# A change to a kernel

A Trainium2 kernel in raw Bass. Each change is traced through the code before it is run; then its result is given, and at the end why.

## The inputs

From the reference program:

~~~python
kernel_name = 'mk_adaln_ffn_d2_seqx_r8_c5d1bc'
~~~

The reference program's inputs, by name, type and shape:

~~~text
x: float32 [64, 32, 512]
cond_128: float32 [64, 128]
fside_S_0: float32 [32]
L0_cond_W0: float32 [128, 128]
L0_cond_b0: float32 [128]
L0_cond_W1: float32 [128, 128]
L0_cond_b1: float32 [128]
L0_cond_W2: float32 [128, 8]
L0_cond_b2: float32 [8]
L0_cond_weight: float32 [8, 32, 32, 1]
L0_cond_bias_k: float32 [8, 32]
L0_ffn_gate_w: float32 [8, 512]
L0_ffn_base_w: float32 [512, 512]
L0_ffn_base_b: float32 [512]
L0_ffn_lora_A: float32 [8, 16, 512]
L0_ffn_lora_B: float32 [8, 512, 16]
L1_cond_weight: float32 [32, 8, 9]
L1_cond_c_weight: float32 [32, 128]
L1_ffn_router_w: float32 [4, 512]
L1_ffn_A: float32 [4, 16, 512]
L1_ffn_B: float32 [4, 512, 16]
~~~

## The kernel

This version passes the check below. Parts that the changes do not touch are left out, as marked.

~~~python
from contextlib import ExitStack
import concourse.bass as bass
from concourse import mybir
F32 = mybir.dt.float32
F32R = mybir.dt.float32r
ALU = mybir.AluOpType
ACT = mybir.ActivationFunctionType
AX_X = mybir.AxisListType.X
P = 128
G = 4
TG = 4
C = 32
BT = P // C
D = 512
DC = D // P
NB = 64
TT = G * TG
TOK = TG * P
# ... lines 19 to 24 left out
LG = ER0 + E0
WX = LG + D
HX = LG + P
PJ = ER1 + E1
QE, QO = 5, 4
NE, NO = QE * PJ, QO * PJ
TAPS = QE + QO
KB = 32 + K0
SCALE0 = 32.0 / 16.0
# ... lines 34 to 40 stand in the diff
        def sem(name):
            return ctx.enter_context(nc.semaphore(name))
        ident = sb("ident", [P, P])
        ones = sb("ones", [P, P])
        ones_r = sb("ones_r", [P, P], F32R)
# ... lines 46 to 51 left out
        lgw_s = sb("lgw_s", [P, DC, LG])
        x1T = sb("x1T", [P, 2, DC, TOK])
        x1_flat = x1T[:, :, :, :].rearrange("p a c n -> p a (c n)")
        wT_s = x1_flat[:, 0, :].rearrange("p (c o) -> p c o", c=DC)
        az_s = x1_flat[:, 1, 0:4 * NE].rearrange("p (m h e) -> p m h e", m=2, h=2)
        lbT_s = x1_flat[:, 1, 4 * NE:4 * NE + D]
# ... lines 58 to 81 left out
        attT = sb("attT", [K0, NB])
        mixT = sb("mixT", [P, TT, BT, C])
        mixbias = sb("mixbias", [P, TT])
# ... lines 85 to 91 stand in the diff
        xw_l = sb("xw_l", [P, DC, WX], F32R)
        base_h, base_l = xw_h[:, :, LG:WX], xw_l[:, :, LG:WX]
        lb_h = sb("lb_h", [P, D], F32R)
        lb_l = sb("lb_l", [P, D], F32R)
        sw_h = sb("sw_h", [P, 2, NE], F32R)
        sw_l = sb("sw_l", [P, 2, NE], F32R)
        uw_h = sb("uw_h", [P, 2, NE], F32R)
        uw_l = sb("uw_l", [P, 2, NE], F32R)
        vw_h = sb("vw_h", [P, 2, NO], F32R)
        vw_l = sb("vw_l", [P, 2, NO], F32R)
# ... lines 102 to 105 left out
        xT_s = sb("xT_s", [P, 2, DC, TOK])
        xTh = sb("xTh", [P, DC, TOK], F32R)
        xTl = sb("xTl", [P, DC, TOK], F32R)
        xp = sb("xp", [P, TG, WX])
        lgs, p0 = xp[:, :, 0:LG], xp[:, :, LG:WX]
        lw = sb("lw", [P, TG, ER0])
        lwTh = sb("lwTh", [P, TOK], F32R)
        lwTl = sb("lwTl", [P, TOK], F32R)
        x1Th = sb("x1Th", [P, DC, TOK], F32R)
        x1Tl = sb("x1Tl", [P, DC, TOK], F32R)
# ... lines 116 to 118 left out
        xsh = sb("xsh", [P, 2, TOK], F32R)
        xsl = sb("xsl", [P, 2, TOK], F32R)
        zh = sb("zh", [P, TG, TAPS, PJ], F32R)
        zl = sb("zl", [P, TG, TAPS, PJ], F32R)
# ... lines 123 to 129 stand in the diff
            return (x1Th, x1Tl) if i < G - 1 else (xTh, xTl)
        def sum_parts(i):
            return (xsh, xsl) if i < G - 1 else (xw_h[:, 0:2, 0:TOK], xw_l[:, 0:2, 0:TOK])
        xs_last = xT_s[:, 0, 0:2, :]
# ... lines 134 to 143 left out
        gate0 = gate_tiles(0, E0)
        gate1 = gate_tiles(1, E1)
        ps = ctx.enter_context(nc.psum_tensor("ps", [P, 8, 512], F32))
        Y = (0, 1, 0, 1)
        DLT = (0, 1, 2, 3)
        DLT_LAST = (4, 5, 0, 1)
        XLG = (0, 1)
        LGM = (6, 0)
# ... lines 152 to 158 stand in the diff
        ctx_b = ps[:, 6, NB:2 * NB]
        attb_b = ps[:, 7, 0:TT * K0]
        psum_b = ps[:, 1, 0:PJ]
        def ring(t, k):
            return RING[(3 * t + "SUV".index(k)) % len(RING)]
        def cols(t):
            return slice(t * P, (t + 1) * P)
        def lg_cols(t):
            return slice(t % 2 * LG, (t % 2 + 1) * LG)
        consts, const_step, ident_ok, out_act, place_step, place_ok, warm_ok, zero_ok = (
            sem(n) for n in ("consts", "const_step", "ident_ok", "out_act", "place_step", "place_ok", "warm_ok", "zero_ok"))
# ... lines 170 to 175 stand in the diff
            sem(n) for n in ("h1_mm", "h1_ok", "h2_mm", "h2_ok", "att_mm", "att_max", "att_exp", "att_inv", "att_ok"))
        attb_mm, attT_mm, attT_ok, prod_ok, agg_ok, mix_ok, mixb_mm, mixb_ok, obc_ok, obc_hi, obc_lo = (
            sem(n) for n in ("attb_mm", "attT_mm", "attT_ok", "prod_ok", "agg_ok", "mix_ok",
                             "mixb_mm", "mixb_ok", "obc_ok", "obc_hi", "obc_lo"))
# ... lines 180 to 187 stand in the diff
                             "lgw_hi", "lgw_lo"))
        gate0_step, dif0_ok, ex0_ok, lw_ok, lwT_mm, lwT_hi, lwT_lo = (
            sem(n) for n in ("gate0_step", "dif0_ok", "ex0_ok", "lw_ok", "lwT_mm", "lwT_hi", "lwT_lo"))
        y_mm, x1_ok, x1_hi, x1_lo, xs_ok, xs_hi, xs_lo = (
            sem(n) for n in ("y_mm", "x1_ok", "x1_hi", "x1_lo", "xs_ok", "xs_hi", "xs_lo"))
        s_mm, u_mm, v_mm, s_ok, ze_ok, zo_ok, ze_hi, zo_hi, ze_lo, zo_lo, z_last = (
            sem(n) for n in ("s_mm", "u_mm", "v_mm", "s_ok", "ze_ok", "zo_ok", "ze_hi", "zo_hi", "ze_lo", "zo_lo", "z_last"))
        pj_mm, pj_ok, gate1_step, dif1_ok, ex1_ok, mw_ok, mwT_mm, mwT_hi, mwT_lo, d_mm, out_ok = (
            sem(n) for n in ("pj_mm", "pj_ok", "gate1_step", "dif1_ok", "ex1_ok", "mw_ok",
# ... lines 197 to 209 left out
        def sum_part(i, n):
            hi, lo = sum_parts(i)
            if i < G - 1:
                pair = x1T[:, i % 2, :, cols(n)].rearrange("p (h s) n -> p h s n", s=2)
                return pair[:, :, 0, :], pair[:, :, 1, :], xs[:, n % 2, :, :], hi[:, :, cols(n)], lo[:, :, cols(n)]
# ... lines 215 to 217 left out
        def _(sp):
            def load_xT(g, c):
                sp.dma_start(xT_s[:, g % 2, c, :], xT[g, :, c, :]).then_inc(xT_in[g % 2][c], 16)
            sp.dma_start(early_s[:, :], early).then_inc(in_early, 16)
# ... lines 222 to 234 stand in the diff
                if g + 2 < G:
                    for c in range(DC):
                        sp.wait_ge(x1_ok, DC * g + c + 1)
                        load_xT(g + 2, c)
                if g:
                    for c in range(DC):
                        sp.wait_ge(out_ok, DC * (g - 1) + c + 1)
                        sp.dma_start(out[g - 1, :, c, :], outb[:, c, :]).then_inc(out_done[c], 16)
            for c in range(DC):
                if c % 2:
                    sp.wait_ge(out_act, c // 2 + 1)
                else:
                    sp.wait_ge(out_ok, DC * (G - 1) + c // 2 + 1)
                sp.dma_start(out[G - 1, :, c, :], outb[:, c, :]).then_inc(out_done[c], 16)
            for c in range(DC):
                sp.wait_ge(out_done[c], 16 * G)
        @block.gpsimd
        def _(pool):
            nc.gpsimd.memset(warm[:, :], 0.0).then_inc(warm_ok, 1)
            nc.gpsimd.memset(ident[:, :], 0.0).then_inc(const_step, 1)
            nc.gpsimd.memset(ones_r[:, :].bitcast(F32), 1.0).then_inc(consts, 1)
            pool.wait_ge(const_step, 1)
            nc.gpsimd.affine_select(out=ident[:, :], in_=ident[:, :], compare_op=ALU.not_equal, fill=1.0,
                                    base=0, pattern=[[-1, P]], channel_multiplier=1).then_inc(consts, 1)
            nc.gpsimd.memset(ones[:, :], 1.0).then_inc(consts, 1)
            nc.gpsimd.memset(lower[:, :, :], 1.0).then_inc(const_step, 1)
            pool.wait_ge(const_step, 2)
            nc.gpsimd.affine_select(out=lower[:, :, :], in_=lower[:, :, :], compare_op=ALU.is_gt, fill=0.0,
                                    base=0, pattern=[[1, E0], [-1, E0]], channel_multiplier=0).then_inc(consts, 1)
            nc.gpsimd.memset(mixT[:, :, :, :].rearrange("p t j o -> p (t j o)"), 0.0).then_inc(zero_ok, 1)
            nc.gpsimd.memset(row_b[:, :].bitcast(F32), 0.0).then_inc(zero_ok, 1)
# ... lines 266 to 274 left out
            def context(g):
                nc.gpsimd.tensor_tensor(pj_ctx[:, :, :], pj_sum[:, :].unsqueeze(1).to_broadcast([P, TG, PJ]),
                                        ctxbias[:, TG * g:TG * (g + 1)].unsqueeze(2).to_broadcast([P, TG, PJ]),
                                        ALU.mult).then_inc(pj_ctx_ok, 1)
            def x_low(g, c):
                pool.wait_ge(x_hi, DC * g + c + 1)
                hi, lo = x_parts(g)
                nc.gpsimd.tensor_tensor(lo[:, c, :], xT_s[:, g % 2, c, :], hi[:, c, :].bitcast(F32),
                                        ALU.subtract).then_inc(x_lo, 1)
            def z_low(p, t):
                pool.wait_ge(ze_hi, TG * p + t + 1)
                nc.gpsimd.tensor_tensor(zl[:, t, 0:QE, :].rearrange("p k e -> p (k e)"), zf[:, t % 2, 0:NE],
                                        zh[:, t, 0:QE, :].bitcast(F32).rearrange("p k e -> p (k e)"),
                                        ALU.subtract).then_inc(ze_lo, 1)
                pool.wait_ge(zo_hi, TG * p + t + 1)
                nc.gpsimd.tensor_tensor(zl[:, t, QE:TAPS, :].rearrange("p k e -> p (k e)"), zf[:, t % 2, NE:NE + NO],
                                        zh[:, t, QE:TAPS, :].bitcast(F32).rearrange("p k e -> p (k e)"),
                                        ALU.subtract).then_inc(zo_lo, 1)
            def x1_low(i, n):
                pool.wait_ge(x1_hi, TG * i + n + 1)
                full, hi, lo = x1_part(i, n)
                nc.gpsimd.tensor_tensor(lo, full, hi.bitcast(F32), ALU.subtract).then_inc(x1_lo, 1)
# ... lines 297 to 318 stand in the diff
                                    tap_h[:, :, :].bitcast(F32).rearrange("p k c -> p (k c)"),
                                    ALU.subtract).then_inc(tap_lo, 1)
            pool.wait_ge(b1_hi, 1)
            nc.gpsimd.tensor_tensor(b1_l[:, :], b1T_s, b1_h[:, :].bitcast(F32), ALU.subtract).then_inc(b1_lo, 1)
# ... lines 323 to 325 left out
            for i in range(1, G):
                p, n = i - 1, i + 1
                if n < G:
                    for c in range(DC):
                        x_low(n, c)
                    if i == 1:
                        pool.wait_ge(ctx_ok, 1)
                        pool.wait_ge(pjsum_ok, 1)
# ... lines 334 to 349 left out
        def _(act):
            act.dma_start(wrep_s[:, :, :], wrep).then_inc(in_wrep, 16)
            act.wait_ge(warm_ok, 1)
            nc.scalar.activation(warm[:, :], warm[:, :], ACT.Gelu)
            def x_high(g, c):
                act.wait_ge(xT_in[g % 2][c], 16 * (g // 2 + 1))
                if g > 1 and c == 0:
                    act.wait_ge(p0_mm, TG * g)
                nc.scalar.activation(x_parts(g)[0][:, c, :], xT_s[:, g % 2, c, :], ACT.Copy).then_inc(x_hi, 1)
            def xl_out(half):
                act.wait_ge(xl_mm, half + 1)
                nc.scalar.activation(lgs[:, 2 * half:2 * half + 2, :],
                                     ps[:, XLG[half], 0:2 * LG].rearrange("p (t e) -> p t e", e=LG),
                                     ACT.Copy).then_inc(xl_ok, 1)
            def xa_out(g, t):
# ... lines 365 to 368 left out
                nc.scalar.activation(xp[:, t, 0:HX], ps[:, P0[t], 0:HX], ACT.Copy).then_inc(xa_ok, 1)
            def p0_out(g, t):
                act.wait_ge(p0_mm, TG * g + t + 1)
                if g == 0:
                    if t == 0:
                        act.wait_ge(agg_ok, 1)
# ... lines 375 to 382 left out
            def z_high(p, t):
# ... lines 384 to 386 left out
                nc.scalar.activation(zh[:, t, 0:QE, :].rearrange("p k e -> p (k e)"), zf[:, t % 2, 0:NE],
                                     ACT.Copy).then_inc(ze_hi, 1)
                act.wait_ge(zo_ok, TG * p + t + 1)
                nc.scalar.activation(zh[:, t, QE:TAPS, :].rearrange("p k e -> p (k e)"), zf[:, t % 2, NE:NE + NO],
                                     ACT.Copy).then_inc(zo_hi, 1)
            def gate_exp(i, g, dif_ok, ex_ok):
                act.wait_ge(dif_ok, i + 1)
                nc.scalar.activation(g["ex"][:, :, :], g["dif"][:, :, :], ACT.Exp).then_inc(ex_ok, 1)
            def lwT_high(i):
                act.wait_ge(lwT_mm, i + 1)
                nc.scalar.activation(lwTh[:, :], ps[:, LWT, :], ACT.Copy).then_inc(lwT_hi, 1)
            def x1_high(i, n):
# ... lines 399 to 406 left out
                nc.scalar.activation(hi, full, ACT.Copy).then_inc(x1_hi, 1)
            def sums_high(i, n):
                act.wait_ge(xs_ok, TG * i + n + 1)
                even, odd, full, hi, lo = sum_part(i, n)
                nc.scalar.activation(hi, full, ACT.Copy).then_inc(xs_hi, 1)
            def mwT_high(p):
                act.wait_ge(mwT_mm, p + 1)
                for a in range(2):
                    nc.scalar.activation(mw_half(mwT, 0, a), mw_half(ps, a, a), ACT.Copy).then_inc(mwT_hi, 1)
            def bias_high(g):
                act.wait_ge(obc_ok, g + 1)
                if g:
                    act.wait_ge(brow_mm, g)
                nc.scalar.activation(row_b[0:K0, :], xs_flat[0:K0, :], ACT.Copy).then_inc(obc_hi, 1)
            def mix_place(g):
                act.wait_ge(agg_ok, MIX_STEPS[g])
                for j in range(BT):
                    rows = slice(j * C, (j + 1) * C)
                    nc.scalar.activation(mixT[rows, TG * g:TG * (g + 1), j, :], agg[rows, TG * g:TG * (g + 1), :],
                                         ACT.Copy).then_inc(mix_ok, 1)
            def base_high(c):
                act.wait_ge(in_base[c], 16)
                nc.scalar.activation(base_h[:, c, :], wT_s[:, c, :], ACT.Copy).then_inc(base_hi, 1)
            act.wait_ge(in_early, 16)
            act.wait_ge(h1_mm, 1)
            nc.scalar.activation(h1T[:, :], ps[:, HID, 0:NB], ACT.Gelu,
                                 bias=early_s[:, A_B0:A_B0 + 1]).then_inc(h1_ok, 1)
            act.wait_ge(h2_mm, 1)
            nc.scalar.activation(h2T[:, :], ps[:, HID, 0:NB], ACT.Gelu,
                                 bias=early_s[:, A_B1:A_B1 + 1]).then_inc(h2_ok, 1)
            act.wait_ge(att_max, 1)
# ... lines 438 to 474 stand in the diff
            act.wait_ge(in_tap, 16)
# ... lines 476 to 481 stand in the diff
                xa_out(1, t)
            bias_high(1)
            act.wait_ge(pjsum_mm, 1)
            nc.scalar.activation(pj_sum[:, :], psum_b, ACT.Copy).then_inc(pjsum_ok, 1)
            for t in range(TG):
                x1_high(0, t)
# ... lines 488 to 498 stand in the diff
                    x_high(n, c)
                for t in range(TG):
                    s_out(p, t)
                    z_high(p, t)
                    x1_high(i, t)
                sums_high(i, 0)
                sums_high(i, 1)
                xa_out(n, 0)
                sums_high(i, 2)
                xa_out(n, 1)
                sums_high(i, 3)
# ... lines 510 to 521 left out
            nc.scalar.activation(ident_r[:, :], ident[:, :], ACT.Copy).then_inc(ident_ok, 1)
# ... lines 523 to 547 left out
            for n, c in enumerate((1, 3)):
                act.wait_ge(d_mm, DC * p + c + 1)
                act.wait_ge(out_done[c], 16 * p)
                nc.scalar.activation(outb[:, c, :], ps[:, DLT_LAST[c], :], ACT.Copy).then_inc(out_act, 1)
        @block.vector
        def _(dve):
            GATE_STEPS = 7
            def gates(i, g, logits, e, scale, step_sem, dif_ok, ex_ok):
# ... lines 556 to 566 left out
                nc.vector.tensor_tensor(g["dif"][:, :, :], logits,
                                        g["top"][:, :].unsqueeze(2).to_broadcast([P, TG, e]),
                                        ALU.subtract).then_inc(dif_ok, 1)
# ... lines 570 to 583 left out
            def mix_sum(step, prod, t0, n):
# ... lines 585 to 588 left out
                nc.vector.reduce_sum(agg[:, t0:t0 + n, :], prod, AX_X).then_inc(agg_ok, 1)
            def mix_half(g, half):
                step = MIX_STEPS[g - 1] + half + 1
                dve.wait_ge(agg_ok, step - 1)
                mix_sum(step, prod_half, TG * g + half * TG // 2, TG // 2)
            def logits(i, t):
                dve.wait_ge(lg_mm, TG * i + 2 * (t // 2) + 2)
                if i == 0:
                    dve.wait_ge(lgsum_ok, 1)
                    dve.wait_ge(mixb_ok, 1)
                nc.vector.scalar_tensor_tensor(out=lgs[:, t, :], in0=lg_sum[:, :], scalar=mixbias[:, TG * i + t:TG * i + t + 1],
                                               in1=ps[:, LGM[t // 2], lg_cols(t)], op0=ALU.mult, op1=ALU.add).then_inc(lg_ok, 1)
            def route0(i):
# ... lines 602 to 605 left out
                nc.vector.tensor_tensor(lw[:, :, :].rearrange("p t (e r) -> p t e r", r=R),
                                        lgs[:, :, 0:ER0].rearrange("p t (e r) -> p t e r", r=R),
                                        gate0["w"][:, :, :].unsqueeze(3).to_broadcast([P, TG, E0, R]),
# ... lines 609 to 615 left out
            def bias_x(i, c):
                dve.wait_ge(brow_mm, i + 1)
                dve.wait_ge(xT_in[i % 2][c], 16 * (i // 2 + 1))
# ... lines 619 to 625 stand in the diff
                dve.wait_ge(y_mm, DC * i + c + 1)
                dve.wait_ge(xb_ok, DC * i + c + 1)
                nc.vector.scalar_tensor_tensor(out=x1T[:, i % 2, c, :], in0=ps[:, Y[c], :],
                                               scalar=side_s[:, S_BB + c:S_BB + c + 1], in1=xT_s[:, i % 2, c, :],
                                               op0=ALU.add, op1=ALU.add).then_inc(x1_ok, 1)
            def z_full(p, t):
# ... lines 632 to 639 left out
                nc.vector.tensor_tensor(zf[:, t % 2, 0:NE], ps[:, ring(t, "U"), 0:NE], s_sb[:, t % 2, :],
                                        ALU.add).then_inc(ze_ok, 1)
                dve.wait_ge(v_mm, TG * p + t + 1)
                nc.vector.tensor_tensor(zf[:, t % 2, NE:NE + NO], ps[:, ring(t, "V"), 0:NO], s_sb[:, t % 2, 0:NO],
                                        ALU.add).then_inc(zo_ok, 1)
            def route1(p):
                dve.wait_ge(pj_mm, p + 1)
                dve.wait_ge(pj_ctx_ok, p + 1)
                nc.vector.tensor_tensor(pj[:, :, :], ps[:, PJB, 0:TG * PJ].rearrange("p (t e) -> p t e", e=PJ),
                                        pj_ctx[:, :, :], ALU.add).then_inc(pj_ok, 1)
# ... lines 650 to 661 left out
            def make_out(p, c):
# ... lines 663 to 665 left out
                nc.vector.tensor_tensor(outb[:, c, :], ps[:, DLT[c], :], x1T[:, p % 2, c, :], ALU.add).then_inc(out_ok, 1)
            def sums(i, n):
# ... lines 668 to 676 left out
                nc.vector.tensor_tensor(full, even, odd, ALU.add).then_inc(xs_ok, 1)
# ... lines 678 to 681 left out
            def x_low(c):
                dve.wait_ge(x_hi, c + 1)
                hi, lo = x_parts(0)
                minus(lo[:, c, :], xT_s[:, 0, c, :], hi[:, c, :]).then_inc(x_lo, 1)
            def base_low(c):
                dve.wait_ge(base_hi, c + 1)
                minus(base_l[:, c, :], wT_s[:, c, :], base_h[:, c, :]).then_inc(base_lo, 1)
# ... lines 689 to 695 left out
            nc.vector.reduce_max(att_m[:, :], ps[0:NB, ATT, 0:K0], AX_X, negate=True).then_inc(att_max, 1)
            dve.wait_ge(att_exp, 1)
            nc.vector.reciprocal(att_r[:, :], att_s[:, :]).then_inc(att_inv, 1)
            dve.wait_ge(att_inv, 1)
            nc.vector.tensor_scalar(att_n[:, :], att_e[:, :], att_r[:, 0:1], None, ALU.mult).then_inc(att_ok, 1)
# ... lines 701 to 715 stand in the diff
                rows = slice(j * C, (j + 1) * C)
                last = nc.vector.tensor_copy(mixbias[rows, :], mixb_b[rows, j:NB:BT])
            last.then_inc(mixb_ok, 1)
            dve.wait_ge(in_side, 16)
            for j in range(BT):
                rows = slice(j * C, (j + 1) * C)
# ... lines 722 to 727 stand in the diff
                logits(0, t)
            dve.wait_ge(consts, 4)
            route0(0)
            bias_low(0)
            dve.wait_ge(lb_hi, 1)
# ... lines 733 to 746 stand in the diff
            dve.wait_ge(agg_ok, MIX_STEPS[G - 1])
            bias_low(1)
            for t in range(TG):
                logits(1, t)
# ... lines 751 to 768 stand in the diff
                    for c in range(DC):
                        make_x1(i, c)
# ... lines 771 to 836 left out
        def _(pe):
            def keep_busy(bank, n):
                for _ in range(n):
                    nc.tensor.matmul(ps[:, bank, 0:2 * P], ones_r[:, :], ones_r[:, :].unsqueeze(1).to_broadcast([P, 2, P]),
                                     start=True, stop=True)
            def hi_lo(dst, stationary, moving, start=True, stop=True):
                n = len(stationary)
                for c in range(n):
                    (sh, sl), (mh, ml) = stationary[c], moving[c]
                    nc.tensor.matmul(dst, sh, mh, start=start and c == 0, stop=False)
                    nc.tensor.matmul(dst, sh, ml, start=False, stop=False)
                    last = nc.tensor.matmul(dst, sl, mh, start=False, stop=stop and c == n - 1)
# ... lines 849 to 863 stand in the diff
                else:
                    pe.wait_ge(xa_ok, TG * (i - 1) + t + 1)
                    if t == 0 and i == 1:
                        pe.wait_ge(xb_ok, DC)
# ... lines 868 to 872 left out
                nc.tensor.matmul(ps[:, LGM[t // 2], lg_cols(t)], mixer(i, t), lgs[:, t, :],
                                 start=True, stop=True).then_inc(lg_mm, 1)
            def x_first(g, t, chunks=range(DC)):
# ... lines 876 to 888 left out
                for c in chunks:
                    pe.wait_ge(x_lo, DC * g + c + 1)
                    last = hi_lo(ps[:, P0[t], 0:HX], [(hi[:, c, cols(t)], lo[:, c, cols(t)])],
                                 [(xw_h[:, c, 0:HX], xw_l[:, c, 0:HX])], start=c == 0, stop=c == DC - 1)
                if chunks[-1] == DC - 1:
                    last.then_inc(xa_mm, 1)
            def x_base(g, t, chunks=range(DC)):
                first = HX if g else LG
                hi, lo = x_parts(g)
                for c in chunks:
                    if g == 0:
                        pe.wait_ge(x_lo, c + 1)
                        pe.wait_ge(base_lo, c + 1)
                    elif c == 0:
                        pe.wait_ge(xa_ok, TG * (g - 1) + t + 1)
                    last = hi_lo(ps[:, P0[t], 0:WX - first], [(hi[:, c, cols(t)], lo[:, c, cols(t)])],
                                 [(xw_h[:, c, first:WX], xw_l[:, c, first:WX])], start=c == 0, stop=c == DC - 1)
                if chunks[-1] == DC - 1:
                    last.then_inc(p0_mm, 1)
            def turn_lw(i):
                pe.wait_ge(lw_ok, i + 1)
                for t in range(TG):
                    last = nc.tensor.transpose(ps[:, LWT, cols(t)], lw[:, t, :], ident[:, :])
                last.then_inc(lwT_mm, 1)
            def mix_base(i, c):
                if c >= 2:
                    pe.wait_ge(x1_ok, DC * i + c - 1)
# ... lines 916 to 922 stand in the diff
                    pe.wait_ge(out_ok, DC * (i - 2) + c + 1)
                if i == 1 and c == 1:
                    pe.wait_ge(pjsum_ok, 1)
                for t in range(TG):
                    pe.wait_ge(p0_ok, TG * i + t + 1)
                    nc.tensor.matmul(ps[:, Y[c], cols(t)], p0[:, t, cols(c)], mixer(i, t), start=t == 0, stop=False)
            def bias_row(i):
                pe.wait_ge(obc_lo, i + 1)
                if i == 0:
                    pe.wait_ge(lwT_lo, 1)
                elif i == 1:
                    pe.wait_ge(prod_ok, MIX_STEPS[G - 1])
                else:
                    pe.wait_ge(mwT_lo, 2 * (i - 1))
                nc.tensor.matmul(ps[:, BROW[i], :], ones_r[0:KB, :], row_b[:, :], start=True, stop=True).then_inc(brow_mm, 1)
            def experts0(i, c):
                if c == 0:
                    pe.wait_ge(lwT_lo, i + 1)
                    if i == 0:
                        pe.wait_ge(lb_lo, 1)
# ... lines 943 to 950 left out
            def project(p, t):
# ... lines 952 to 958 left out
                if p == 0 and t == 0:
                    pe.wait_ge(suv_lo, 3)
# ... lines 961 to 966 left out
                hi_lo(ps[:, ring(t, "S"), 0:NE], [(sum_h[:, h, cols(t)], sum_l[:, h, cols(t)]) for h in range(2)],
                      [(sw_h[:, h, :], sw_l[:, h, :]) for h in range(2)]).then_inc(s_mm, 1)
# ... lines 969 to 978 left out
                hi_lo(ps[:, ring(t, "V"), 0:NO],
                      [(x1_h[:, 2 * h + 1, cols(t)], x1_l[:, 2 * h + 1, cols(t)]) for h in range(2)],
                      [(vw_h[:, h, :], vw_l[:, h, :]) for h in range(2)]).then_inc(v_mm, 1)
            def taps(p):
                if p < G - 1:
                    pe.wait_ge(xb_ok, DC * (p + 2))
                else:
                    pe.wait_ge(mwT_lo, 2 * p)
                for ready, odd, ks in ((ze_lo, False, range(QE)), (zo_lo, True, range(QE, TAPS))):
# ... lines 988 to 992 left out
                    last = hi_lo(ps[:, PJB, 0:TG * PJ], [(tap_h[:, k, :], tap_l[:, k, :]) for k in ks],
                                 [(zh[:, :, k, :], zl[:, :, k, :]) for k in ks], start=not odd, stop=odd)
                last.then_inc(pj_mm, 1)
            def turn_mw(p):
                pe.wait_ge(mw_ok, p + 1)
                for q in range(TG // 2):
                    last = nc.tensor.transpose(ps[:, MWT, q * P:(q + 1) * P],
                                               mw[:, 2 * q:2 * q + 2, :].rearrange("p a e -> p (a e)"), ident[:, :])
                last.then_inc(mwT_mm, 1)
            def experts1(p, c):
# ... lines 1003 to 1020 left out
                nc.tensor.matmul(ps[:, bank, :], b1_l[:, cols(c)], mwT[:, :], start=False, stop=True).then_inc(d_mm, 1)
            def place_x1(c):
# ... lines 1023 to 1029 left out
                for part in x1_parts(G - 1):
                    nc.tensor.matmul(ps[:, DLT_LAST[c], :], ident_r[:, :], part[:, c, :],
                                     start=part is x1_parts(G - 1)[0], stop=False)
            pe.wait_ge(consts, 1)
            keep_busy(4, 12)
# ... lines 1035 to 1089 stand in the diff
                    x_first(1, t, (c,))
# ... lines 1091 to 1109 stand in the diff
                for t in range(TG):
                    project(p, t)
                x_first(n, 0)
# ... lines 1113 to 1116 left out
                x_base(n, 0)
# ... lines 1118 to 1150 left out
def kernel(**inputs):
# ... lines 1152 to 1156 left out
    def by_chunk(m):
        return m.reshape(*m.shape[:-1], 2, P, 2).swapaxes(-1, -2)
    def rows_by_chunk(m):
        return by_chunk(m.T).reshape(-1, DC, P).transpose(2, 1, 0)
    xT = by_chunk(a["x"].reshape(G, TOK, D)).transpose(0, 4, 2, 3, 1).reshape(G, P, DC, TOK)
    early = _np.zeros((P, A_N), _np.float32)
    early[:, A_COND:A_COND + NB] = a["cond_128"].T
    early[:, A_W0:A_W0 + P] = a["L0_cond_W0"]
    early[:, A_W1:A_W1 + P] = a["L0_cond_W1"]
    early[:, A_W2:A_W2 + K0] = a["L0_cond_W2"]
    early[:, A_B0] = a["L0_cond_b0"]
    early[:, A_B1] = a["L0_cond_b1"]
    early[0, A_B2:A_B2 + K0] = a["L0_cond_b2"]
    early[0:K0, A_MB:A_MB + P] = _np.tile(a["L0_cond_bias_k"], (1, BT))
    side = _np.zeros((P, S_N), _np.float32)
    side[:, S_CTX:S_CTX + P] = _np.tile(a["L1_cond_c_weight"].T, (1, BT))
    side[:, S_FS] = _np.tile(a["fside_S_0"], BT)
    side[:, S_BB:S_BB + DC] = by_chunk(a["L0_ffn_base_b"]).reshape(DC, P).T
# ... lines 1175 to 1180 stand in the diff
    rows = _np.concatenate([a["L1_ffn_A"].reshape(ER1, D), a["L1_ffn_router_w"]], 0).T
    padded = _np.zeros((D + 16, PJ), _np.float32)
    padded[4:4 + D] = rows
    az = _np.zeros((P, 2, 2, QE, PJ), _np.float32)
    for m in range(2):
        for h in range(2):
            for q in range(QE):
                first = 2 * (P * h + q) + m
                az[:, m, h, q] = padded[first:first + 2 * P:2]
    tapw = _np.zeros((BT, C, TAPS, BT, C), _np.float32)
    conv = a["L1_cond_weight"]
    CI = conv.shape[1]
    for n in range(TAPS):
        k = 2 * n if n < QE else 2 * (n - QE) + 1
        for g in range(C // CI):
            own = slice(g * CI, (g + 1) * CI)
            for j in range(BT):
# ... lines 1198 to 1204 stand in the diff
        args.append(nc.dram_tensor(f"in_{name}_dram", v.shape, _mybir.dt.from_np(v.dtype), kind="ExternalInput").ap())
    args.append(nc.dram_tensor("out_0_dram", (G, P, DC, TOK), F32, kind="ExternalOutput").ap())
    two_layer_mixer(nc, *args)
    r = _run(nc, [arrays], core_ids=[0])
    o = _np.asarray(r.results[0]["out_0_dram"]).reshape(G, P, 2, 2, TOK)
    return o.transpose(0, 4, 2, 1, 3).reshape(NB, C, D)
~~~

## The check

Each version is built for the chip and then run in the instruction-level simulator with its race detector on. The run must end, and the outputs must be finite and agree with the reference within bounds. A version can fail by a data race, a semaphore race, a deadlock, NaN or inf, wrong values, a read of memory that it has not written, or a refusal by the build. The simulator fills memory that was never written with NaN and refuses most reads of bytes that still belong to an earlier tile. The race detector takes semaphore waits and drains, with what follows from them, as order. Queue order serves between TensorE's matmuls and transposes, except in the row-tile case below; on another engine it does not order a compute instruction's write after an earlier compute instruction's read, whatever the distance. It also counts as data races, when nothing orders them, two engines on one PSUM bank and 32-partition quadrant, reads included; two matmuls from different row tiles of one tiling mode into one bank and quadrant; and two Pool instructions in which different Q7 cores both read or both write the same 16 partitions, the cores being counted from each operand's start partition. A wait on an engine's compute instruction covers its earlier compute instructions. Most reads of SBUF or PSUM bytes last written under another tensor's name are refused, padding included.

## Change 1, to the kernel above

~~~diff
--- before.py
+++ after.py
@@ -34,7 +34,7 @@
 SCALE1 = 16.0 / 16.0 ** 0.5
 A_COND, A_W0, A_W1, A_W2, A_B0, A_B1, A_B2, A_MB, A_N = 0, 64, 192, 320, 328, 329, 330, 338, 466
 S_CTX, S_FS, S_BB, S_N = 0, 128, 129, 133
-def two_layer_mixer(nc: bass.Bass, xT, early, wrep, lgw, wT, lbT, az, tapw, b1T, side, out):
+def two_layer_mixer(nc: bass.Bass, xT, early, wrep, lgw, wT, wrow, lbT, az, tapw, b1T, side, out):
     with ExitStack() as ctx:
         def sb(name, shape, dt=F32):
             return ctx.enter_context(nc.sbuf_tensor(name, shape, dt))
@@ -85,7 +85,6 @@
         ctxbias = sb("ctxbias", [P, TT])
         lg_sum = sb("lg_sum", [P, LG])
         pj_sum = sb("pj_sum", [P, PJ])
-        row_w = sb("row_w", [1, D])
         sum_w = sb("sum_w", [P, DC])
         row_b = sb("row_b", [KB, TOK], F32R)
         xw_h = sb("xw_h", [P, DC, WX], F32R)
@@ -123,7 +122,10 @@
         mwT = sb("mwT", [P, TOK], F32R)
         prods = [p0[:, :, 0:C * K0].rearrange("p t (o k) -> p t o k", o=C),
                  x1_flat[:, 0, 0:TG * C * K0].rearrange("p (t o k) -> p t o k", t=TG, o=C)]
-        ud = x1_flat[:, 0, 2 * TOK:2 * TOK + 2 * NO].rearrange("p (h e) -> p h e", h=2)
+        ud = sb("ud", [P, 2, NO])
+        wrow_s = p0
+        lgw_t = lw[:, :, :].rearrange("p t e -> p (t e)")[:, 0:3 * LG].rearrange("p (c e) -> p c e", c=3)
+        az_t = sb("az_t", [P, 3, PJ])
         def x_parts(g):
             return (xTh, xTl) if g else (x1Th, x1Tl)
         def x1_parts(i):
@@ -152,7 +154,7 @@
         P0 = (2, 3, 4, 5)
         LWT, PJB, MWT = 6, 7, 7
         RING = (2, 3, 4, 5)
-        HID, ATT, LGS, BSUM, WSUM = 7, 6, 5, 1, 1
+        HID, ATT, LGS = 7, 6, 1
         BROW = (6, 7, 7, 7)
         attT_b = ps[0:K0, 6, 0:NB]
         mixb_b = ps[:, 6, 0:NB]
@@ -170,6 +172,7 @@
         in_early, in_wrep, in_lgw, in_side, in_lb, in_az, in_tap, in_b1 = (
             sem(f"in_{n}") for n in ("early", "wrep", "lgw", "side", "lb", "az", "tap", "b1"))
         in_base = [sem(f"in_base{c}") for c in range(DC)]
+        in_wrow = [sem(f"in_wrow{c}") for c in range(DC)]
         xT_in = [[sem(f"xT_in{a}{c}") for c in range(DC)] for a in range(2)]
         out_done = [sem(f"out_done{c}") for c in range(DC)]
         h1_mm, h1_ok, h2_mm, h2_ok, att_mm, att_max, att_exp, att_inv, att_ok = (
@@ -180,8 +183,8 @@
         base_hi, base_lo, lb_hi, lb_lo, dif_ok, suv_hi, suv_lo, tap_hi, tap_lo, b1_hi, b1_lo = (
             sem(n) for n in ("base_hi", "base_lo", "lb_hi", "lb_lo", "dif_ok", "suv_hi", "suv_lo",
                              "tap_hi", "tap_lo", "b1_hi", "b1_lo"))
-        lgsum_mm, lgsum_ok, bsum_mm, bsum_ok, wsum_mm, wsum_ok, brow_mm, xb_ok, ctx_mm, ctx_ok, pjsum_mm, pjsum_ok, pj_ctx_ok = (
-            sem(n) for n in ("lgsum_mm", "lgsum_ok", "bsum_mm", "bsum_ok", "wsum_mm", "wsum_ok", "brow_mm", "xb_ok", "ctx_mm", "ctx_ok",
+        lgt_ok, lgsum_mm, lgsum_ok, azt_ok, wsum_ok, brow_mm, xb_ok, ctx_mm, ctx_ok, pjsum_mm, pjsum_ok, pj_ctx_ok = (
+            sem(n) for n in ("lgt_ok", "lgsum_mm", "lgsum_ok", "azt_ok", "wsum_ok", "brow_mm", "xb_ok", "ctx_mm", "ctx_ok",
                              "pjsum_mm", "pjsum_ok", "pj_ctx_ok"))
         x_hi, x_lo, xl_mm, xl_ok, xa_mm, xa_ok, p0_mm, p0_ok, lg_mm, lg_ok, lgw_hi, lgw_lo = (
             sem(n) for n in ("x_hi", "x_lo", "xl_mm", "xl_ok", "xa_mm", "xa_ok", "p0_mm", "p0_ok", "lg_mm", "lg_ok",
@@ -222,13 +225,15 @@
             sp.dma_start(lgw_s[:, :, :], lgw).then_inc(in_lgw, 16)
             for c in range(DC):
                 load_xT(0, c)
+                sp.dma_start(wT_s[:, c, :], wT[:, c, :]).then_inc(in_base[c], 16)
             sp.dma_start(side_s[:, :], side).then_inc(in_side, 16)
-            for c in range(DC):
-                sp.dma_start(wT_s[:, c, :], wT[:, c, :]).then_inc(in_base[c], 16)
             sp.dma_start(az_s, az).then_inc(in_az, 16)
             sp.dma_start(lbT_s, lbT).then_inc(in_lb, 16)
             for c in range(DC):
                 load_xT(1, c)
+            sp.wait_ge(agg_ok, 1)
+            for c in range(DC):
+                sp.dma_start(wrow_s[:, c, :], wrow[:, c, :]).then_inc(in_wrow[c], 16)
             sp.dma_start(tapw_s, tapw).then_inc(in_tap, 16)
             sp.dma_start(b1T_s, b1T).then_inc(in_b1, 16)
             for g in range(G):
@@ -297,22 +302,31 @@
             def shifted_low(n, lo, full, hi):
                 pool.wait_ge(suv_hi, n)
                 nc.gpsimd.tensor_tensor(lo, full, hi.bitcast(F32), ALU.subtract).then_inc(suv_lo, 1)
+            pool.wait_ge(in_lgw, 16)
+            nc.gpsimd.tensor_tensor(lgw_t[:, 0:2, :], lgw_s[:, 0:2, :], lgw_s[:, 2:4, :], ALU.add).then_inc(const_step, 1)
+            pool.wait_ge(const_step, 3)
+            nc.gpsimd.tensor_tensor(lgw_t[:, 2, :], lgw_t[:, 0, :], lgw_t[:, 1, :], ALU.add).then_inc(lgt_ok, 1)
             pool.wait_ge(in_early, 16)
             pool.wait_ge(attT_ok, 1)
             bias_rows(0)
             pool.wait_ge(in_az, 16)
             nc.gpsimd.tensor_tensor(ue[:, :, :], az_s[:, 0, :, :], az_s[:, 1, :, :], ALU.subtract).then_inc(dif_ok, 1)
+            nc.gpsimd.tensor_tensor(az_t[:, 0:2, :], az_s[:, 0, :, 2 * PJ:3 * PJ], az_s[:, 1, :, 2 * PJ:3 * PJ],
+                                    ALU.add).then_inc(const_step, 1)
+            pool.wait_ge(const_step, 4)
+            nc.gpsimd.tensor_tensor(az_t[:, 2, :], az_t[:, 0, :], az_t[:, 1, :], ALU.add).then_inc(azt_ok, 1)
             pool.wait_ge(base_lo, DC)
-            pool.wait_ge(base_hi, DC)
-            nc.gpsimd.tensor_tensor(ud, az_s[:, 0, :, PJ:NE], az_s[:, 1, :, 0:NO], ALU.subtract).then_inc(dif_ok, 1)
+            x_low(1, 0)
+            x_low(1, 1)
+            pool.wait_ge(lb_lo, 1)
+            x_low(1, 2)
+            x_low(1, 3)
+            nc.gpsimd.tensor_tensor(ud[:, :, :], az_s[:, 0, :, PJ:NE], az_s[:, 1, :, 0:NO], ALU.subtract).then_inc(dif_ok, 1)
             shifted_low(1, sw_l[:, :, :], az_s[:, 1, :, :], sw_h[:, :, :])
-            pool.wait_ge(lb_lo, 1)
-            for c in range(DC):
-                x_low(1, c)
             pool.wait_ge(dif_ok, 1)
             shifted_low(2, uw_l[:, :, :], ue[:, :, :], uw_h[:, :, :])
             pool.wait_ge(dif_ok, 2)
-            shifted_low(3, vw_l[:, :, :], ud, vw_h[:, :, :])
+            shifted_low(3, vw_l[:, :, :], ud[:, :, :], vw_h[:, :, :])
             bias_rows(1)
             pool.wait_ge(tap_hi, 1)
             nc.gpsimd.tensor_tensor(tap_l[:, :, :].rearrange("p k c -> p (k c)"), tapw_s,
@@ -438,37 +452,37 @@
             nc.scalar.activation(att_e[:, :], ps[0:NB, ATT, 0:K0], ACT.Exp, bias=att_m[:, :],
                                  accum_out=att_s[:, :]).then_inc(att_exp, 1)
             x_high(0, 0)
-            x_high(0, 1)
+            base_high(0)
             act.wait_ge(attT_mm, 1)
             nc.scalar.activation(attT[:, :], attT_b, ACT.Copy).then_inc(attT_ok, 1)
-            x_high(0, 2)
-            x_high(0, 3)
-            base_high(0)
+            for c in range(1, DC):
+                x_high(0, c)
+                base_high(c)
+            act.wait_ge(zero_ok, 1)
+            mix_place(0)
+            xl_out(0)
+            xl_out(1)
+            nc.scalar.activation(xw_h[:, :, 0:LG], lgw_s[:, :, :], ACT.Copy).then_inc(lgw_hi, 1)
+            act.wait_ge(in_az, 16)
+            nc.scalar.activation(sw_h[:, :, :], az_s[:, 1, :, :], ACT.Copy).then_inc(suv_hi, 1)
+            x_high(1, 0)
+            x_high(1, 1)
             act.wait_ge(lgsum_mm, 1)
             nc.scalar.activation(lg_sum[:, :], ps[:, LGS, 0:LG], ACT.Copy).then_inc(lgsum_ok, 1)
-            base_high(1)
-            xl_out(0)
-            base_high(2)
-            base_high(3)
-            xl_out(1)
-            nc.scalar.activation(xw_h[:, :, 0:LG], lgw_s[:, :, :], ACT.Copy).then_inc(lgw_hi, 1)
-            act.wait_ge(zero_ok, 1)
-            mix_place(0)
-            act.wait_ge(in_az, 16)
-            nc.scalar.activation(sw_h[:, :, :], az_s[:, 1, :, :], ACT.Copy).then_inc(suv_hi, 1)
             act.wait_ge(zero_ok, 2)
             bias_high(0)
+            gate_exp(0, gate0, dif0_ok, ex0_ok)
+            act.wait_ge(in_lb, 16)
+            nc.scalar.activation(lb_h[:, :], lbT_s, ACT.Copy).then_inc(lb_hi, 1)
+            x_high(1, 2)
+            x_high(1, 3)
             act.wait_ge(dif_ok, 1)
             nc.scalar.activation(uw_h[:, :, :], ue[:, :, :], ACT.Copy).then_inc(suv_hi, 1)
-            act.wait_ge(in_lb, 16)
-            nc.scalar.activation(lb_h[:, :], lbT_s, ACT.Copy).then_inc(lb_hi, 1)
-            act.wait_ge(dif_ok, 2)
-            nc.scalar.activation(vw_h[:, :, :], ud, ACT.Copy).then_inc(suv_hi, 1)
-            gate_exp(0, gate0, dif0_ok, ex0_ok)
-            act.wait_ge(bsum_mm, 1)
-            nc.scalar.activation(row_w[:, :], ps[0:1, BSUM, :], ACT.Copy).then_inc(bsum_ok, 1)
             for c in range(DC):
-                x_high(1, c)
+                act.wait_ge(in_wrow[c], 16)
+                nc.scalar.activation(wrow_s[:, c, :], wrow_s[:, c, :], ACT.Copy,
+                                     accum_out=sum_w[:, c:c + 1]).then_inc(wsum_ok, 1)
+            act.wait_ge(wsum_ok, DC)
             for t in range(TG):
                 p0_out(0, t)
             lwT_high(0)
@@ -476,6 +490,8 @@
             nc.scalar.activation(tap_h[:, :, :].rearrange("p k c -> p (k c)"), tapw_s, ACT.Copy).then_inc(tap_hi, 1)
             act.wait_ge(in_b1, 16)
             nc.scalar.activation(b1_h[:, :], b1T_s, ACT.Copy).then_inc(b1_hi, 1)
+            act.wait_ge(dif_ok, 2)
+            nc.scalar.activation(vw_h[:, :, :], ud[:, :, :], ACT.Copy).then_inc(suv_hi, 1)
             for g in range(1, G):
                 mix_place(g)
             for t in range(TG):
@@ -488,11 +504,13 @@
             gate_exp(1, gate0, dif0_ok, ex0_ok)
             p0_out(1, 0)
             p0_out(1, 1)
+            sums_high(0, 0)
+            sums_high(0, 1)
             p0_out(1, 2)
             lwT_high(1)
             p0_out(1, 3)
-            for t in range(TG):
-                sums_high(0, t)
+            sums_high(0, 2)
+            sums_high(0, 3)
             for i in range(1, G - 1):
                 p, n = i - 1, i + 1
                 for c in range(DC):
@@ -619,7 +637,7 @@
                 dve.wait_ge(x_lo, DC * i + c + 1)
                 if i == 0:
                     dve.wait_ge(xl_mm, 2)
-                    dve.wait_ge(wsum_ok, 1)
+                    dve.wait_ge(wsum_ok, DC)
                 nc.vector.scalar_tensor_tensor(out=xT_s[:, i % 2, c, :], in0=ps[:, BROW[i], :], scalar=sum_w[:, c:c + 1],
                                                in1=xT_s[:, i % 2, c, :], op0=ALU.mult, op1=ALU.add).then_inc(xb_ok, 1)
             def make_x1(i, c):
@@ -701,15 +719,13 @@
             nc.vector.scalar_tensor_tensor(out=att_d[:, :, :], in0=att_e[:, :].unsqueeze(1).to_broadcast([NB, TT, K0]),
                                            scalar=att_r[:, 0:1], in1=tile_of[:, :].unsqueeze(2).to_broadcast([NB, TT, K0]),
                                            op0=ALU.mult, op1=ALU.mult).then_inc(att_ok, 1)
-            for c in range(DC):
-                x_low(c)
+            x_low(0)
             base_low(0)
+            x_low(1)
+            base_low(1)
             dve.wait_ge(attb_mm, 1)
             dve.wait_ge(in_wrep, 16)
             mix_sum(1, prods[0], 0, TG)
-            base_low(1)
-            base_low(2)
-            base_low(3)
             dve.wait_ge(mixb_mm, 1)
             dve.wait_ge(ctx_mm, 1)
             for j in range(BT):
@@ -722,6 +738,10 @@
                 last = nc.vector.tensor_scalar(ctxbias[rows, :], ctx_b[rows, j:NB:BT],
                                                side_s[rows, S_FS:S_FS + 1], None, ALU.add)
             last.then_inc(ctx_ok, 1)
+            x_low(2)
+            base_low(2)
+            x_low(3)
+            base_low(3)
             dve.wait_ge(lgw_hi, 1)
             minus(xw_l[:, :, 0:LG], lgw_s[:, :, :], xw_h[:, :, 0:LG]).then_inc(lgw_lo, 1)
             for t in range(TG):
@@ -733,14 +753,11 @@
             minus(lb_l[:, :], lbT_s, lb_h[:, :]).then_inc(lb_lo, 1)
             dve.wait_ge(base_lo, DC)
             mix_sum(2, prods[1], TG, TG)
-            dve.wait_ge(wsum_mm, 1)
-            nc.vector.tensor_copy(sum_w[:, :], ps[:, WSUM, 0:DC]).then_inc(wsum_ok, 1)
             mix_half(2, 0)
             lwT_low(0)
             mix_half(2, 1)
             mix_half(3, 0)
             mix_half(3, 1)
-            dve.wait_ge(suv_lo, 3)
             for c in range(DC):
                 bias_x(0, c)
                 make_x1(0, c)
@@ -751,18 +768,21 @@
             route0(1)
             sums(0, 0)
             sums(0, 1)
+            bias_x(1, 0)
             lwT_low(1)
-            bias_x(1, 0)
             sums_low(0, 0)
             sums(0, 2)
+            bias_x(1, 1)
             sums_low(0, 1)
             sums(0, 3)
             make_x1(1, 0)
             sums_low(0, 2)
             sums_low(0, 3)
-            for c in range(1, DC):
-                bias_x(1, c)
-                make_x1(1, c)
+            make_x1(1, 1)
+            bias_x(1, 2)
+            make_x1(1, 2)
+            bias_x(1, 3)
+            make_x1(1, 3)
             for i in range(1, G - 1):
                 p, n = i - 1, i + 1
                 if i > 1:
@@ -849,15 +869,14 @@
                 return last
             def mixer(i, t):
                 return mixT[:, TG * i + t, :, :].rearrange("p j o -> p (j o)")
-            def x_logits(half, tiles=(0, 1)):
+            def x_logits(c):
                 pe.wait_ge(in_lgw, 16)
-                for t in (2 * half + a for a in tiles):
-                    for c in range(DC):
-                        pe.wait_ge(xT_in[0][c], 16)
-                        last = nc.tensor.matmul(ps[:, XLG[half], lg_cols(t)], xT_s[:, 0, c, cols(t)], lgw_s[:, c, :],
-                                                start=c == 0, stop=c == DC - 1)
-                if tiles[-1]:
-                    last.then_inc(xl_mm, 1)
+                pe.wait_ge(xT_in[0][c], 16)
+                for t in range(TG):
+                    last = nc.tensor.matmul(ps[:, XLG[t // 2], lg_cols(t)], xT_s[:, 0, c, cols(t)], lgw_s[:, c, :],
+                                            start=c + t % 2 == 0, stop=c == DC - 1 and t % 2 == 1)
+                    if c == DC - 1 and t % 2:
+                        last.then_inc(xl_mm, 1)
             def mix_logits(i, t):
                 if i == 0:
                     pe.wait_ge(xl_ok, t // 2 + 1)
@@ -916,7 +935,7 @@
                 elif i < 2:
                     pe.wait_ge(lg_ok, TG * (i + 1))
                     if i == 0:
-                        pe.wait_ge(wsum_ok, 1)
+                        pe.wait_ge(lgsum_ok, 1)
                     else:
                         pe.wait_ge(x1_ok, DC * i)
                 else:
@@ -1035,55 +1054,43 @@
             pe.wait_ge(in_early, 16)
             nc.tensor.matmul(ps[:, HID, 0:NB], early_s[:, A_W0:A_W0 + P], early_s[:, A_COND:A_COND + NB],
                              start=True, stop=True).then_inc(h1_mm, 1)
-            keep_busy(4, 4)
+            keep_busy(4, 2)
             pe.wait_ge(h1_ok, 1)
             nc.tensor.matmul(ps[:, HID, 0:NB], early_s[:, A_W1:A_W1 + P], h1T[:, :], start=True, stop=True).then_inc(h2_mm, 1)
             pe.wait_ge(consts, 3)
             nc.tensor.matmul(ps[0:NB, ATT, 0:K0], ones[0:1, 0:NB], early_s[0:1, A_B2:A_B2 + K0], start=True, stop=False)
-            keep_busy(4, 4)
+            keep_busy(4, 2)
             pe.wait_ge(h2_ok, 1)
             nc.tensor.matmul(ps[0:NB, ATT, 0:K0], h2T[:, :], early_s[:, A_W2:A_W2 + K0], start=False, stop=True).then_inc(att_mm, 1)
-            pe.wait_ge(in_lgw, 16)
-            for c in range(DC):
-                last = nc.tensor.matmul(ps[:, LGS, 0:LG], ones[:, :], lgw_s[:, c, :], start=c == 0, stop=c == DC - 1)
-            last.then_inc(lgsum_mm, 1)
-            keep_busy(4, 2)
-            x_logits(0, (0,))
+            x_logits(0)
             pe.wait_ge(att_ok, 1)
             nc.tensor.transpose(attT_b, att_n[:, :], ident[0:NB, 0:NB]).then_inc(attT_mm, 1)
             pe.wait_ge(place_ok, 1)
             pe.wait_ge(att_ok, 2)
             nc.tensor.matmul(attb_b, place_r[:, :, :].rearrange("b j c -> b (j c)"),
                              att_d[:, :, :].rearrange("b t k -> b (t k)"), start=True, stop=True).then_inc(attb_mm, 1)
-            x_logits(0, (1,))
             x_logits(1)
+            for t in range(TG):
+                x_base(0, t, (0,))
             pe.wait_ge(attT_ok, 1)
             nc.tensor.matmul(mixb_b, early_s[0:K0, A_MB:A_MB + P], attT[:, :], start=True, stop=True).then_inc(mixb_mm, 1)
             pe.wait_ge(in_side, 16)
             nc.tensor.matmul(ctx_b, side_s[:, S_CTX:S_CTX + P], early_s[:, A_COND:A_COND + NB],
                              start=True, stop=True).then_inc(ctx_mm, 1)
-            pe.wait_ge(lgsum_ok, 1)
-            for t in range(TG):
-                x_base(0, t, (0,))
+            x_logits(2)
+            x_logits(3)
             for t in range(TG):
                 x_base(0, t, (1,))
+            pe.wait_ge(xl_ok, 2)
+            pe.wait_ge(lgt_ok, 1)
+            nc.tensor.matmul(ps[:, LGS, 0:LG], ones[:, :], lgw_t[:, 2, :], start=True, stop=True).then_inc(lgsum_mm, 1)
             pe.wait_ge(mixb_ok, 1)
             pe.wait_ge(ctx_ok, 1)
             for t in range(TG):
                 mix_logits(0, t)
-            pe.wait_ge(base_lo, DC)
-            for n, part in enumerate((base_h, base_l)):
-                for c in range(DC):
-                    last = nc.tensor.matmul(ps[:, BSUM, :], ones_r[:, :], part[:, c, :],
-                                            start=n + c == 0, stop=n == 1 and c == DC - 1)
-            last.then_inc(bsum_mm, 1)
             for c in range(2, DC):
                 for t in range(TG):
                     x_base(0, t, (c,))
-            pe.wait_ge(bsum_ok, 1)
-            for c in range(DC):
-                last = nc.tensor.matmul(ps[:, WSUM, c:c + 1], row_w[0:1, cols(c)], ones[0:1, 0:1], start=True, stop=True)
-            last.then_inc(wsum_mm, 1)
             turn_lw(0)
             for c in range(DC):
                 for t in range(TG):
@@ -1091,19 +1098,15 @@
             make_y(0)
             for t in range(TG):
                 mix_logits(1, t)
-            pe.wait_ge(in_az, 16)
+            pe.wait_ge(azt_ok, 1)
             pe.wait_ge(x1_ok, DC)
-            for m in range(2):
-                for h in range(2):
-                    last = nc.tensor.matmul(psum_b, ones[:, :], az_s[:, m, h, 2 * PJ:3 * PJ],
-                                            start=m + h == 0, stop=m + h == 2)
-            last.then_inc(pjsum_mm, 1)
+            nc.tensor.matmul(psum_b, ones[:, :], az_t[:, 2, :], start=True, stop=True).then_inc(pjsum_mm, 1)
             x_base(1, 0)
             x_base(1, 1)
+            bias_row(1)
             x_base(1, 2)
             turn_lw(1)
             x_base(1, 3)
-            bias_row(1)
             for i in range(1, G - 1):
                 p, n = i - 1, i + 1
                 make_y(i)
@@ -1175,6 +1178,7 @@
     wrep = _np.tile(a["L0_cond_weight"][..., 0].transpose(2, 1, 0), (BT, 1, 1))
     lgw = rows_by_chunk(_np.concatenate([a["L0_ffn_lora_A"].reshape(ER0, D), a["L0_ffn_gate_w"]], 0).T)
     wT = rows_by_chunk(by_chunk(a["L0_ffn_base_w"].T).reshape(D, D))
+    wrow = by_chunk(a["L0_ffn_base_w"].T).reshape(D, DC, P).transpose(2, 1, 0)
     lbT = by_chunk(a["L0_ffn_lora_B"].transpose(0, 2, 1)).reshape(ER0, D)
     b1T = by_chunk(a["L1_ffn_B"].transpose(0, 2, 1)).reshape(ER1, D)
     b1T = _np.concatenate([b1T, b1T], 0)
@@ -1198,7 +1202,7 @@
                 tapw[j, own, n, j, own] = conv[own, :, TAPS - 1 - k].T
     arrays, args = {}, []
     nc = _bacc.Bacc("TRN2", target_bir_lowering=False, num_devices=1)
-    for name, v in (("xT", xT), ("early", early), ("wrep", wrep), ("lgw", lgw), ("wT", wT), ("lbT", lbT),
+    for name, v in (("xT", xT), ("early", early), ("wrep", wrep), ("lgw", lgw), ("wT", wT), ("wrow", wrow), ("lbT", lbT),
                     ("az", az.reshape(P, 2, 2, NE)), ("tapw", tapw.reshape(P, TAPS * P)), ("b1T", b1T), ("side", side)):
         v = _np.ascontiguousarray(v)
         arrays[f"in_{name}_dram"] = v
~~~

### Trace

1. The hunks in order.
- Signature and host: new DRAM input `wrow`.
- Buffers: `row_w` goes. `ud` and `az_t` become own tensors; `wrow_s = p0`, and `lgw_t` is a view of `lw`.
- Banks: `LGS` 5→1; `BSUM`, `WSUM` go.
- Semaphores: `in_wrow`, `lgt_ok`, `azt_ok` added; `bsum_*` and `wsum_mm` trimmed; `wsum_ok` now counts to 4.
- SP: `wT` earlier, `wrow` after `agg_ok` 1.
- Pool: two chunk sums; `x_low(1, c)` before `ud`.
- ACT: reordered; four row sums with `accum_out`; `vw_h` later; `sums_high(0, ·)` interleaved.
- DVE: low parts reordered, `suv_lo` wait removed, `bias_x(1, ·)` interleaved.
- PE: `x_logits(c)` by chunk, one `lgsum` and one `psum_b` matmul, earlier `bias_row(1)`, and `mix_base` waits `lgsum_ok`.

2. Host and shapes. `by_chunk(W.T)` reshaped to (D, DC, P) and transposed gives (P, DC, D): entry [p, c, d] is the weight from input d to output (c, p). A sum over d is what the removed ones-matmul plus transpose produced. `wrow_s` is [P, 4, 512], equal in shape. The argument lists agree, with `wrow` between `wT` and `lbT` in both.

3. Does `lgw_t` fit in `lw`? Transposing `lw[:, t, :]` into `lwTh` of 128 partitions indicates ER0 = 128, so `lw` holds 512 columns. With ER0 = E0·R, 3·LG fits whenever R is at least 3; rank 16 in `SCALE0` gives 3·136 = 408. Space: `ud` and `az_t` cost about 44·PJ bytes against 2048 freed, about 1 KiB growth for PJ = 68; the total cannot be formed.

4. `const_step` counts. Printed Pool increments are `ident` 1, `lower` 2, `lgw_t` 3, `az_t` 4, with waits 1, 2, 3, 4 on the same queue, each preceding the next increment. No printed line increments it elsewhere; lines 266 to 274 are unseen. Each second add therefore has its semaphore wait, which the Trainium skill requires between dependent Pool instructions across cores. The sums are (0+2)+(1+3) for `lgw`, and m then h for `az`: both equal the old four-term accumulations.

5. Is `lgw_t` overwritten while PE reads it? The next writer of `lw` is `route0(0)`. DVE first passes `dve.wait_ge(lgsum_ok, 1)` in `logits(0, t)`, and that copy follows `lgsum_mm`. Closed by that wait.

6. Interleaved groups in `x_logits`. Bank 0: c=0, t=0 has `start` true; c=0, t=1 has it false; c=1..3 are all false. The first clears the bank's bits, so t=1 overwrites its own disjoint columns at c=0 and adds afterwards. Bank 1 is alike for t=2, 3. The Trainium skill (PSUM) names this idiom: `first_mm` only on the first matmul in the bank. Between chunks PE writes banks 7, 6 and 2 to 5, never 0 or 1. At c=3, `xl_mm` reaches 1 after t=1 and 2 after t=3, so `xl_out(0)` reads bank 0 while PE is in bank 1.

7. Bank 1 as `LGS`. `pe.wait_ge(xl_ok, 2)` precedes the start matmul, so ACT has finished reading bank 1. The next bank 1 writer is `mix_base(0, 1)`, guarded by `lgsum_ok`. Bank 5 no longer carries `LGS`, so `x_base(0, 3, (0,))` needs no `lgsum_ok`; `keep_busy` in bank 4 is TensorE order.

8. `wrow` into `p0`. `prods[0]` lies in the same bytes. SP waits `agg_ok` 1, raised by the reduction that reads it. ACT waits `in_wrow[c]` at 16, one semaphore per transfer, then copies in place and sums into `sum_w[:, c]`. ACT then waits `wsum_ok` 4 before `p0_out(0, t)` overwrites `p0`, and DVE waits 4 before using `sum_w`. `lgs` is a disjoint column range. ScalarE's accumulator output is used already for `att_s`.

9. Can the SP wait deadlock? `agg_ok` 1 needs `attb_mm`, `in_wrep`, `x_low(0..1)` and `base_low(0..1)`. PE before `attb_mm` needs only `x_logits(0)` and `att_ok`; ACT passes `attT_mm` and reaches `x_high(0, 1)`, `base_high(1)`. All their loads are issued before the SP wait. Then `mix_place(0)`, `xl_out`, `lgw_hi`, `lgsum`, `logits(0)` and `gate_exp(0)` follow one another with no back edge; PE's `x_base(0, t, (0,))` and `(1,)` need only low parts that DVE makes before `mix_sum(1)`.

10. `x_lo` has two producers: DVE for 1 to 4, Pool for 5 to 16. Could Pool's increment stand in for DVE's? Pool first passes `pool.wait_ge(base_lo, DC)`; `base_low(3)` is after `x_low(3)` on DVE. So Pool's increments come after all four. The removed `base_hi` wait follows from `base_lo`.

11. Removed `dve.wait_ge(suv_lo, 3)`. It held back `make_x1(0, c)`, which formerly overwrote `ud` in `x1_flat[:, 0]`; `ud` is now separate. Half 0 holds otherwise `wT_s` and `prods[1]`, covered by `base_lo` and the `agg_ok` waits. What about `az_s` in half 1, overwritten by `make_x1(1, c)` while Pool's `ud` and `sw_l` reads now come after `x_low(1, 3)`? `bias_x(1, c)` waits `brow_mm` 2; `bias_row(1)` waits `obc_lo` 2; `bias_low(1)` needs `bias_high(1)`, which waits `obc_ok` 2 from Pool's `bias_rows(1)`. That stands after `shifted_low(3)` in Pool's program, and a wait covers earlier instructions. `bias_high(1)` likewise covers ACT's `sw_h` read. PE no longer reads `az_s`. Closed by that chain.

12. `suv_hi` order: sw 1, uw 2, vw 3, all ACT. `vw_h` now waits after `tap_h` and `b1_h`, which need only loads. Pool reaches `ud` without waiting on `vw_h`: no cycle.

13. Group 1. DVE runs `sums(0, 0)`, `sums(0, 1)`, then `bias_x(1, 0)`, needing PE's `bias_row(1)`, now before `turn_lw(1)`. Its `obc_lo` 2 comes from `bias_low(1)`, earlier on DVE. ACT's `sums_high(0, 0..1)` before `p0_out(1, 2)` need the sums already issued. `lwT_low(1)` then receives `turn_lw(1)`. PE's `mix_base(1, 2)` waits `x1_ok` 5, from `make_x1(1, 0)`, and c=3 waits 6, from `make_x1(1, 1)`, which no later bias step blocks. `bias_x(1, ·)` reads bank 7; the next printed writer there, `taps(0)`, waits `xb_ok` 8. No cycle or collision.

14. `psum_b`: one matmul after `azt_ok` and `x1_ok` 4, so DVE has finished bank 1; `mix_base(1, 1)` still waits `pjsum_ok`. The aliases in lines 58 to 81 and 102 to 105 are unseen, so `ue`, `tapw_s` and `b1T_s` cannot be placed.

15. Weighing. No fault was found. The riskiest new access is the `wrow` load into `p0` with its in-place sums, closed by `sp.wait_ge(agg_ok, 1)` and `act.wait_ge(wsum_ok, DC)`; next is the `az_s` overwrite without `suv_lo`, closed through `obc_ok` and `brow_mm`. The remaining risk is in unseen aliases and waits. The forecast is that the version passes.

Verdict before the run: it passes the check (chance of passing: 84 in 100).

### Result

The version passed the check. It also gave the right result on a Trainium2 chip.

## Why change 1 passed

A near version failed with a data race:

~~~text
RaceCondition: Single-core race (core 0)
WRITE(xp) without proper synchronization with prior op READ(xp) which is Pool instruction #16, but this WRITE is only synchronized with Pool instructions through #13.
Prior Instruction I-146 :  PL TensorTensor wait:S[const_step]>=3 out=[dt.float32@xp_set+1296:[[2592, 128], [1, 136]]] in=[dt.float32@xp_set:[[2592, 128], [1, 136]], dt.float32@xp_set+648:[[2592, 128], [1, 136]]] op=AluOpType.add  update:S[lgt_ok]++1
Current Instruction I-340 : ACT Activation wait:S[xl_mm]>=1 out=[dt.float32@xp_set:[[2592, 128], [648, 2], [1, 136]]] in=[dt.float32@ps_set:[[4096, 128], [1, 272]], 0, 1, 0] func=ActivationFunctionType.Copy  update:S[xl_ok]++1
~~~

From that version to this one:

~~~diff
--- before.py
+++ after.py
@@ -125,5 +125,5 @@
         ud = sb("ud", [P, 2, NO])
         wrow_s = p0
-        lgw_t = xp[:, 0:3, 0:LG]
+        lgw_t = lw[:, :, :].rearrange("p t e -> p (t e)")[:, 0:3 * LG].rearrange("p (c e) -> p c e", c=3)
         az_t = sb("az_t", [P, 3, PJ])
         def x_parts(g):
~~~

The place where it could most easily have broken is the scratch for the `lgw` sum. Pool writes two partial sums into `lgw_t` and reads them back in the add that raises `lgt_ok`. PE then reads `lgw_t[:, 2, :]`.

In the near version `lgw_t = xp[:, 0:3, 0:LG]` is the memory of `lgs`. `xl_out(0)` writes tiles 0 and 1 of it after only `act.wait_ge(xl_mm, half + 1)`. Nothing in that wait follows Pool's add. The message names the pair: Pool I-146 reads `xp` at offsets 0 and 648, and ACT I-340 writes two rows of 136 there. ACT was ordered with Pool only through #13; the read is #16.

In this version `lgw_t` lies in `lw`: 3·136 = 408 columns of 512. The next printed writer of `lw` is `route0(0)`. Before it, `logits(0, t)` runs `dve.wait_ge(lgsum_ok, 1)`. That semaphore follows `lgsum_mm`, whose matmul follows `pe.wait_ge(lgt_ok, 1)`. So both Pool's reads and PE's read are finished.

The rule is the statement of the check: semaphore waits, with what follows from them, count as order. The skill page likewise calls the engines unsynchronized.

The trace in hindsight. The forecast was right. Step 5 decided it: it named `route0(0)` as the next writer of `lw` and the `lgsum_ok` wait; step 3 gave the fit, 408 of 512 columns. Step 15 ranked the `wrow` load as riskiest, while the near version broke at `lgw_t`.

One false step, 9: "needs only `x_logits(0)` and `att_ok`". Before `attb_mm`, PE also waits on `consts`, `in_early`, `h1_ok`, `h2_ok` and `place_ok`. In the printed lines none of these five waits depends on `wrow`, so no cycle follows.

Step 11 rested on left-out lines: the bodies of `bias_rows` and `bias_low`. Steps 4, 9 and 14 also touch unseen lines. The result settles, for the simulator, the doubts over space and over the `ue`, `tapw_s` and `b1T_s` aliases.

To carry over. When a change puts a temporary into a buffer that is idle for a while, find the next writer of exactly those bytes and follow its waits back to the temporary's last reader on every engine. Two idle buffers of sufficient size can differ in that alone.
